# A change to a kernel

A Trainium2 kernel in raw Bass. Each change is traced through the code before it is run; then its result is given, and at the end why.

## The inputs

The reference program's inputs, by name, type and shape:

~~~text
L0_attn_x: float32 [4, 1024, 128]
L0_attn_wq: float32 [128, 128]
L0_attn_wk: float32 [128, 128]
L0_attn_wv: float32 [128, 128]
L0_attn_wo_w: float32 [128, 128]
L0_attn_wo_b: float32 [128]
L0_ffn_gate_w: float32 [128, 8]
L0_ffn_gate_b: float32 [8]
L0_ffn_w1: float32 [8, 128, 512]
L0_ffn_b1: float32 [8, 512]
L0_ffn_w2: float32 [8, 512, 128]
L0_ffn_b2: float32 [8, 128]
L1_attn_Wq: float32 [128, 128]
L1_attn_Wk: float32 [128, 128]
L1_attn_Wv: float32 [128, 128]
L1_attn_Wo: float32 [128, 128]
L1_ffn_w_gate: float32 [352, 128]
L1_ffn_w_up: float32 [352, 128]
L1_ffn_w_down: float32 [128, 352]
~~~

## The kernel

This version passes the check below. Parts that the changes do not touch are left out, as marked.

~~~python
import math
import struct
from contextlib import ExitStack
import concourse.bass as bass
from concourse import mybir
P = 128
HALF = 512
TH = HALF // P
DK = 8
G = 4
NG = 4
T = 8
NH = 2
E, FC = 8, 4
BLK = 16
NB = 4
PHASES = [(0, 0), (0, 1), (1, 0), (0, 2), (1, 1), (0, 3), (1, 2), (1, 3)]
PHASE_OF = {lb: p for p, lb in enumerate(PHASES)}
STEPS = [[(g, qh, kt) for qh in range(NH) for g in range(NG) for kt in range(T)],
         [(g, qh, kt) for qh in range(NH) for g in range(NG) for kt in range(TH * (qh + 1))]]
QUADS = [[(g, qt, kh) for qh in range(NH) for g in range(NG) for qt in range(TH * qh, TH * qh + TH)
          for kh in range(NH if layer == 0 else 1 + qh)] for layer in range(2)]
NT = 2 * T + E - 1
RING = 7
AHEAD = 12
LEAD = 26
W_STEPS, W_FIRST, X_STEPS = 12, 7, 4
POOL_STEPS = 8
class Plan:
    def __init__(self):
        self.slots = []
        self.start = []
        self.place = {}
        at = LEAD + AHEAD
        for layer, b in PHASES:
            self.start.append(at)
            at += len(STEPS[layer])
        self.end = at
        for p, (layer, b) in enumerate(PHASES):
            i = self.start[p]
            for s in STEPS[layer]:
                self.slot(i)["step"] = (p,) + s
                self.slot(i + 1)["pv"] = (p,) + s
                g, qh, kt = s
                if g % 2 and kt == self.kts(p, qh) - 1:
                    self.slot(i + 1)["out"] = (p, g // 2, qh)
                    self.force(i + 2, ("fin", p, g // 2, qh))
                i += 1
            i = self.start[p] - AHEAD
            for q in QUADS[layer]:
                self.slot(i)["quad"] = (p,) + q
                g, qt, kh = q
                if qt % TH == TH - 1 and kh == (NH - 1 if layer == 0 else qt // TH):
                    self.slot(i)["combine"] = (p, g, qt // TH)
                    self.force(i + 1, ("mtr", p, g, qt // TH))
                    self.slot(i + 2)["sp"].append(("rows", p, g, qt // TH))
                i += 1
        self.prepare(0, 0)
        self.weights(12)
        for b in range(2):
            self.slot(LEAD + AHEAD - 2 + 24 * b)["sp"].append(("zero", b))
        for p, (layer, b) in enumerate(PHASES):
            if layer == 0:
                self.finish(p)
                if p:
                    self.tiles(p)
            else:
                self.finish(p)
            if p + 1 < len(PHASES):
                if PHASES[p + 1][0] == 0:
                    self.prepare(p + 1, self.start[p] + 2 if p else self.gated[p] + 2 * T + 2)
                    if p == 0:
                        self.tiles(p)
                else:
                    lead = max(self.start[p], self.done[PHASE_OF[0, PHASES[p + 1][1]]]) + 1
                    self.prepare(p + 1, lead)
        self.number()
    def kts(self, p, qh):
        return T if PHASES[p][0] == 0 else TH * (qh + 1)
    def slot(self, i):
        while len(self.slots) <= i:
            self.slots.append(dict(step=None, pv=None, out=None, quad=None, combine=None, xs=[], act=[],
                                   late=[], pool=[], sp=[], small=[[] for _ in range(4)]))
        return self.slots[i]
    def force(self, i, event):
        self.slot(i)["xs"].append(event)
        return i
    def put(self, i, event, most=0):
        if not most:
            for k in range(3):
                if not self.slot(i + k)["xs"]:
                    return self.force(i + k, event)
            most = 2
        while len(self.slot(i)["xs"]) >= most:
            i += 1
        return self.force(i, event)
    def chain(self, key, i, steps, every=1):
        place = max(self.place.get(key, 0), 4 * i)
        at = []
        for e in steps:
            self.slot(place // 4)["small"][place % 4].append(e)
            at.append(place // 4)
            place += every
        self.place[key] = place
        return at
    done = {}
    def finish(self, p):
        layer, b = PHASES[p]
        for h in range(NH):
            i = self.start[p] + len([s for s in STEPS[layer] if s[1] <= h]) + 2
            if layer == 0:
                self.put(i - 12, ("cT", p, h))
            i = self.put(i, ("of", p, h))
            i = self.put(i + 1, ("fp", p, h))
        self.done[p] = max(self.done.get(p, 0), i + 1)
        if layer == 1:
            self.done[p] = max(self.done[p], self.ffn_done[p] + 1)
            self.slot(self.done[p])["sp"].append(("put", b))
        return i
    ffn_done = {}
    moved = 0
    def tiles(self, p):
        layer, b = PHASES[p]
        i = self.gated[p]
        for c in range(2 * T):
            self.slot(i + 1 + c)["pool"].append(("scatter", p, c))
        first = max(i + 3 + 2 * T, self.moved + 1)
        for n in range(2):
            self.slot(max(i + 1 + 2 * T, self.moved + 1))["sp"].append(("wt", p, n))
            self.slot(max(i + 2 + 2 * T, self.moved + 1))["sp"].append(("xs", p, n))
        to = {0: self.start[1] - 10, 1: self.start[3] - 4, 2: self.start[5] - 4, 3: self.start[6] - 8}[b]
        j = self.put(first, ("y", p, -1))
        self.slot(j + 1)["sp"].append(("xs", p, 2))
        for n in range(NT):
            i = max(j + 1, first + n * (to - first) // NT)
            j = self.put(i, ("unit", p, n), 0 if p else 2)
            j = self.put(j + 1, ("y", p, n), 0 if p else 2)
            self.slot(j + 1)["sp"].append(("ys", p, n))
            if n + 2 < NT:
                self.slot(j + 1)["sp"].append(("wt", p, n + 2))
            if n + 3 < NT:
                self.slot(j + 1)["sp"].append(("xs", p, n + 3))
        self.moved = j + 1
        i = j + 2
        for k in range(2):
            for t in range(T):
                i = max(i, j + 2)
                self.slot(i + t // 2)["pool"].append(("gather", p, k, t))
            i = self.chain("comb", i + T // 2 + 1, [("comb", p, k, h) for h in range(NH)], 2)[-1] + 1
        self.done[p] = max(self.done.get(p, 0), i + 1)
    gated = {}
    def weights(self, i):
        self.chain("w", i, [("wq", k) for k in range(W_FIRST)])
        self.place["w"] = 4 * self.start[0] + 8
        at = self.chain("w", 0, [("wq", k) for k in range(W_FIRST, W_STEPS)], 2)[-1]
        for m in range(3):
            at = self.put(at + 1, ("wT", m))
        self.slot(at + 1)["sp"].append(("ones",))
    def prepare(self, p, at):
        layer, b = PHASES[p]
        if layer == 0 and b:
            self.slot(max(0, at - 3))["sp"].append(("x", b))
        i = self.chain("ln", at, [("stats", p, t) for t in range(0, T, 2)]
                       + [("means", p, t) for t in range(0, T, TH)] + [("var", p)])[-1]
        self.slot(i)["pool"].append(("rstd", p))
        i = self.chain("ln", i + 1, [("norm", p, t) for t in range(0, T, 2)])[-1]
        for h in range(NH):
            i = self.put(i + 1, ("xT", p, h), 3)
        first = i
        for q in (1, 0):
            for h in range(NH):
                if layer == 0:
                    i = self.put(i + 1, ("pj", p, q, h, "a"), 3)
                    i = self.put(i, ("pj", p, q, h, "b"), 3)
                    if p:
                        self.slot(i)["pool"].append(("sum", p, q, h))
                        self.slot(i + 1)["pool"].append(("rem", p, q, h))
                    else:
                        self.slot(i + 1)["small"][3].append(("rem", p, q, h))
                    self.slot(i + 1)["act"].append(("hi", p, q, h))
                    self.slot(i + 1)["late"].append(("mid", p, q, h))
                else:
                    i = self.put(i + 1, ("pj", p, q, h, ""), 3)
                    self.slot(i + 1)["act"].append(("mid", p, q, h))
                self.slot(i + 2)["pool"].append(("lo", p, q, h))
                if q == 0 or h:
                    self.slot(i + (3 if p or q or not h else 10))["sp"].append(("store", p, q, h))
        for h in range(NH):
            for g in range(NG):
                self.slot(i + (6, 8 if p else 11)[h] + g)["sp"].append(("load", p, h, g))
        if layer == 0:
            j = self.put(i + 1 if p else self.start[0] + 2, ("lg", p))
        for h in range(NH):
            i = self.put(i + 1, ("v", p, h))
        if layer == 0:
            j = self.chain("gate", j + 1, [("best", p, t) for t in range(0, T, 2)]
                           + [("which", p, t) for t in range(0, T, 2)] + [("diff", p)])[-1]
            self.slot(j)["late"].append(("gates", p))
            j = self.chain("gate", j + 1, [(k, p) for k in ("soft0", "soft1", "soft2", "hits", "scan", "weigh", "cw")])[-1]
            j = self.put(j + 1, ("rt", p))
            j = self.chain("gate", j + 1, [(k, p) for k in ("need", "round", "ends", "starts", "place", "own",
                                                            "posf", "pos", "past", "upto", "whose")])[-1]
            self.gated[p] = max(i, j)
        else:
            for h in range(NH):
                j = self.chain("fp4", first + 1, [("xq", p, h, k) for k in range(X_STEPS)])[-1]
                i = max(i, self.rounding(j + 1, ("xq", p, h)))
                i = self.put(i + 1, ("xqT", p, h))
            for t in range(T):
                i = self.put(i + 1, ("gu", p, t, 0))
                i = self.put(i, ("gu", p, t, 1))
                j = self.chain("fp4", i + 1, [("hq", p, t, k) for k in range(X_STEPS)])[-1]
                k = self.rounding(j + 1, ("hq", p, t))
                k = self.put(k + 1, ("turn", p, t))
                self.place["pool"] = max(self.place["pool"], k)
                self.ffn_done[p] = self.put(k + 1, ("down", p, t))
                i = max(i, j + 1)
    def rounding(self, i, what):
        i = max(i, self.place.get("pool", 0))
        self.slot(i)["late"].append(("abs",) + what)
        for k in range(0, POOL_STEPS, 2):
            i += 1
            self.slot(i)["pool"].append(("round",) + what + (k,))
        self.place["pool"] = i
        self.place["fp4"] = 4 * (i + 1)
        return i
    def number(self):
        self.steps, self.quads, self.outs, self.mtrs, self.combines, self.masks = {}, {}, {}, {}, {}, {}
        self.xs, self.by, self.fins, self.ring = {}, {}, {}, []
        self.parts, self.parts0, self.pools = {}, {}, {}
        self.at = {"E": {}, "M": {}, "X": {}}
        taken = {"A": 0, "D": 0}
        mid = 0
        for s in self.slots:
            if s["step"] is not None:
                self.steps[s["step"]] = len(self.steps)
                p, g, qh, kt = s["step"]
                if PHASES[p][0] == 1 and kt // TH == qh:
                    self.masks[s["step"]] = len(self.masks)
            if s["quad"] is not None:
                self.quads[s["quad"]] = len(self.quads)
            if s["out"] is not None:
                self.outs[s["out"]] = len(self.outs)
            if s["combine"] is not None:
                self.combines[s["combine"]] = len(self.combines)
            for j in range(4):
                for kind, key, n in (("E", s["step"], self.steps), ("M", s["quad"], self.quads)):
                    if key is not None:
                        k = 4 * n[key] + j
                        self.at[kind][k] = len(self.ring)
                        self.ring.append((kind, k))
            for e in s["xs"]:
                who = "D" if e[0] in ("pj", "lg", "rt", "mtr", "fin", "gu", "down", "fp") else "A"
                k = len(self.xs)
                self.xs[e] = k
                self.by[e] = (who, taken[who])
                taken[who] += 1
                self.at["X"][k] = len(self.ring)
                self.ring.append(("X", e))
                if e[0] == "fin":
                    self.fins[e[1:]] = len(self.fins)
                if e[0] == "mtr":
                    self.mtrs[e[1:]] = len(self.mtrs)
                if e[0] == "pj" and e[4] != "a":
                    self.parts[e[1:4]] = len(self.parts)
                    if e[4] == "b":
                        self.parts0[e[1:4]] = len(self.parts0)
            s["pool"].sort(key=lambda e: e[0] in ("scatter", "gather"))
            for e in s["pool"]:
                if e[0] == "round" and e[-1] == POOL_STEPS - 2:
                    self.pools[e[1:-1]] = len(self.pools)
    def bank(self, kind, k):
        return self.at[kind][k] % RING
PLAN = Plan()
def two_layer_block(nc, x, wqa0, wqb0, wka0, wkb0, wv0, wo0, gate_w, gate_b, w1, b1, w2, b2wo,
                    wq1, wk1, wv1, wo1, wg, wu, wd, rope_c, rope_s, ident_d, diag_d, expert_d, out,
                    scratch):
    f32, bf16, u32 = mybir.dt.float32, mybir.dt.bfloat16, mybir.dt.uint32
    ALU, ACT, X = mybir.AluOpType, mybir.ActivationFunctionType, mybir.AxisListType.X
    plan = PLAN
    B, S, D = x.shape
    H = NG * G
    F = w1.shape[2]
    F1 = wg.shape[0]
    FC1 = -(-F1 // P)
    FL = F1 - (FC1 - 1) * P
    SCALE = 1.0 / math.sqrt(DK)
    EPS = 1e-5
    VC = DK + 1
    VW = 3 * VC
    OW = 32
    MROW = 6 * DK
    ROWS = MROW + 2
    NEG = -1e30
    ONES = struct.unpack("f", struct.pack("I", 0x3F803F80))[0]
    NX = 3
    SPLIT, SHIFT = 2.0 ** 22 + 1.0, 1.5 * 2.0 ** 22
    WHOLE = 1.5 * 2.0 ** 23
    ctx = ExitStack()
    with ctx:
        def sb(name, shape, dt=f32):
            return ctx.enter_context(nc.sbuf_tensor(name, shape, dt))
        def ps(name, width):
            return ctx.enter_context(nc.psum_tensor(name, [P, width], f32))
        def sem(name):
            return ctx.enter_context(nc.semaphore(name))
        names = ["wqa0", "wqb0", "wka0", "wkb0", "wv0", "wo0", "wq1", "wk1", "wv1", "wo1"]
        W = {n: sb("s_" + n, [P, D]) for n in names}
# ... lines 309 to 335 left out
        stats = sb("stats", [P, T, 6])
        mv = sb("mv", [P, T, 2])
        var = sb("var", [P, T])
# ... lines 339 to 343 left out
        QX = [sb(f"QX{i}", [P, NH, H // 2, HALF], bf16) for i in range(2)]
        KX = [sb(f"KX{i}", [P, H // 2, S], bf16) for i in range(2)]
        VX = [sb(f"VX{i}", [P, T, H // 2 * VW]) for i in range(2)]
        PR = sb("PR", [P, 2, G * HALF])
# ... lines 348 to 367 left out
        before = sb("before", [P, E * 2 * T + E])
# ... lines 369 to 371 left out
        posf = sb("posf", [P, 2 * T])
        at = [sb(f"at{i}", [P, 2 * T], u32) for i in range(2)]
        past = sb("past", [P, NT, E])
        upto = sb("upto", [P, NT])
        whose = [sb(f"whose{i}", [P, NT], u32) for i in range(2)]
        cw = [sb(f"cw{i}", [P, T, E + 1]) for i in range(2)]
        cT = sb("cT", [E + 1, HALF])
# ... lines 379 to 382 left out
        hq = sb("hq", [P, F1])
        NBK = (2 * FC1 * D + F1) // BLK
# ... lines 385 to 387 left out
        xqT = sb("xqT", [P, S])
# ... lines 389 to 415 left out
        def keys(t, h, lo, hi, rows):
            r = 64 * (h % 2)
            return t[r:r + rows, h // 2, lo:hi]
        def queries(t, h, lo, hi, rows):
            r = 64 * (h % 2)
            return t[r:r + rows, lo // HALF, h // 2, lo % HALF:(hi - 1) % HALF + 1]
        xs = [nc.dram_tensor(f"rows_in{i}", (NT * P, D), f32, kind="Internal").ap() for i in range(2)]
        ys = [nc.dram_tensor(f"rows_out{i}", (NT * P, D), f32, kind="Internal").ap() for i in range(2)]
# ... lines 424 to 427 left out
        PARTS = ((0, 0, 1, 1, 0, 2), (0, 1, 0, 1, 2, 0))
# ... lines 429 to 434 left out
]
# ... lines 436 to 444 left out
        def tile(p, n):
            return NT * PHASES[p][1] + n
        def tile_before(N, k):
            return PHASE_OF[0, (N - k) // NT], (N - k) % NT
        def values(p, h, kt):
            g, j = h // G, h % G
            at_ = VW * (G * (g // 2) + j) + VC * (g % 2)
            return VX[p % 2][:, kt, at_:at_ + 2 * VC]
        def mm(dst, lhsT, rhs, start=True, stop=True, **kw):
            return nc.tensor.matmul(dst, lhsT, rhs, start=start, stop=stop, **kw)
        def turn(dst, src):
            return nc.tensor.transpose(dst, src, ident[0:src.shape[0], 0:src.shape[0]])
        def copy(dst, src):
            return nc.scalar.activation(dst, src, ACT.Copy)
        def flat(t, i):
            return t[:, TH * i:TH * i + TH, :].rearrange("p t d -> p (t d)")
        def blocks(t):
            return t.rearrange("p (n k) -> p n k", k=BLK)
        def wide(t, n):
            return t[:, 0:n // BLK].rearrange("p (n o) -> p n o", o=1).to_broadcast([P, n // BLK, BLK])
        def bank(e):
            return ring[plan.bank("X", plan.xs[e])]
        def filled(e):
            return plan.xs[e] + 1
        def freed(e):
            who, k = plan.by[e]
            return s_freed[who], k + 1
        def turned(N):
            return yx[(N + 1) % 2][:, D:D + P]
        def sums(n):
            return hid[n % 2][:, :] if n in (2, 3) else ra[:, n % 2, :]
        def left(n):
            return oT[n % 2][:, :] if n in (2, 3) else rb[:, n % 2, :]
        def quantized(w):
            if w[0] == "xq":
                return flat(xn[1], w[2]), flat(xn[1], w[2]), HALF
            return hs[:, :], hq[:, :], F1
        with nc.Block() as block:
            @block.sync
            def _(sp):
# ... lines 485 to 494 left out
                for dst, src in loads_d:
                    sp.dma_start(dst, src).then_inc(s_wD, 16)
                sp.wait_ge(s_wD, 16 * len(loads_d))
                for s in plan.slots:
                    for e in s["sp"]:
# ... lines 500 to 507 left out
                        if e[0] == "ones":
                            sp.wait_ge(s_x, filled(("wT", 2)))
                            for o in range(2):
                                r = 64 * o + MROW
# ... lines 512 to 522 left out
                        if e[0] == "load":
                            _, p, qh, g = e
                            if g == 0:
# ... lines 526 to 531 left out
                                if p >= 2:
                                    sp.wait_ge(s_e, 4 * (plan.steps[(p - 2,) + STEPS[PHASES[p - 2][0]][-1]] + 1))
                            hs_ = slice(G // 2 * g, G // 2 * g + G // 2)
                            for o in range(2):
# ... lines 536 to 542 left out
                        if e[0] == "rows":
                            _, p, g, qh = e
                            sp.wait_ge(*freed(("mtr", p, g, qh)))
                            for o in range(2):
                                for a in range(2):
# ... lines 548 to 552 left out
                        if e[0] == "wt":
# ... lines 554 to 557 left out
                            if N >= 2:
                                sp.wait_ge(*freed(("unit",) + tile_before(N, 2)))
                                sp.wait_ge(s_x, filled(("y",) + tile_before(N, 2)))
                            ex = sp.value_load(whose[b % 2][0:1, n:n + 1], min_val=0, max_val=E - 1)
# ... lines 562 to 567 left out
                        if e[0] == "xs":
# ... lines 569 to 571 left out
                            if N >= 2:
                                P_, n_ = tile_before(N, 2)
                                sp.wait_ge(s_x, filled(("y", P_, n_ - 1)))
                            sp.dma_start(xg[N % 2][:, :], xs[b % 2][P * n:P * n + P, :]).then_inc(s_xg[N % 2], 16)
                        if e[0] == "ys":
                            _, p, n = e
# ... lines 578 to 583 left out
                        if e[0] == "put":
                            b = e[1]
                            p = PHASE_OF[1, b]
                            sp.wait_ge(*freed(max([("fp", p, NH - 1), ("down", p, T - 1)], key=plan.xs.get)))
                            sp.dma_start(out_v[b], xr[b % NX][:, :, :]).then_inc(s_out[b], 16)
                for b in range(B):
                    sp.wait_ge(s_out[b], 16)
                for q in range(3):
                    sp.wait_ge(s_scr[q], 96 * len(PHASES))
                for g in range(NG):
                    sp.wait_ge(s_op[g], 64 * len(PHASES))
                    sp.wait_ge(s_oq[g], 32 * len(PHASES))
                sp.wait_ge(s_row, 64 * len(plan.mtrs))
                for i in range(2):
                    sp.wait_ge(s_ys[i], 16 * (NT * B // 2))
                    sp.wait_ge(s_wt[i], 48 * (NT * B // 2))
            @block.gpsimd
            def _(pool):
# ... lines 602 to 604 left out
                for i in range(2):
                    nc.gpsimd.memset(cw[i][:, :, :], 1.0).then_inc(s_pre, 1)
                nc.gpsimd.memset(KX[0][:, :, :].rearrange("p h n -> p (h n)").bitcast(f32), ONES).then_inc(s_pre, 1)
                def clear(i):
                    v3 = VX[i][:, :, :].rearrange("p t (n w) -> p (t n) w", w=VW)
                    nc.gpsimd.memset(v3[:, :, DK:VW:2 * VC], 1.0).then_inc(s_pre, 1)
                    nc.gpsimd.memset(v3[:, :, VC:2 * VC], 0.0).then_inc(s_pre, 1)
# ... lines 612 to 619 left out
                rounds = lows = 0
                def pace(s, late=False):
                    if s["pv"] is not None and not late:
                        pool.wait_ge(s_pv, plan.steps[s["pv"]] + 1)
                    elif s["quad"] is not None:
                        pool.wait_ge(s_mr, 4 * (plan.quads[s["quad"]] + 1))
                for s in plan.slots:
                    for e in s["pool"]:
                        if e[0] == "rstd":
                            p = e[1]
                            pool.wait_ge(s_var, p + 1)
                            nc.gpsimd.tensor_tensor(rstd[:, :], var[:, :], minus_half[:, :], ALU.pow).then_inc(s_rstd, 1)
                        if e[0] in ("sum", "rem", "lo"):
                            _, p, q, h = e
                            n = plan.parts[p, q, h]
                            half = slice(HALF * h, HALF * h + HALF)
                        if e[0] == "sum":
                            pool.wait_ge(*freed(("pj", p, q, h, "b")))
                            nc.gpsimd.tensor_tensor(sums(n), sums(n), left(n),
                                                    ALU.add).then_inc(s_sum, 1)
# ... lines 640 to 678 left out
                        if e[0] == "round":
# ... lines 680 to 683 left out
                            for k in (k0, k0 + 1):
# ... lines 685 to 687 left out
                                if k == 1:
                                    pool.wait_ge(s_pl, rounds)
                                    if w[0] == "hq" and w[2]:
                                        pool.wait_ge(s_x, filled(("turn", w[1], w[2] - 1)))
                                    ins = nc.gpsimd.tensor_scalar(dst, b_, SPLIT, None, ALU.mult)
                                if k in (2, 3):
# ... lines 694 to 711 left out
            def _(act):
                act.wait_ge(s_set, 1)
                copy(warm[:, :], minus_half[:, 0:1])
                def exps(s, js):
# ... lines 716 to 720 left out
                    if n >= 2:
                        act.wait_ge(s_pv, n - 1)
                    for j in js:
                        k = 4 * n + j
                        act.wait_ge(s_e, k + 1)
                        nc.scalar.activation(PR[:, n % 2, HALF * j + off:HALF * j + HALF],
                                             ring[plan.bank("E", k)][:, off:HALF], ACT.Exp,
                                             scale=SCALE).then_inc(s_ex, 1)
                for i, s in enumerate(plan.slots):
# ... lines 730 to 742 left out
                    for e in s["act"]:
# ... lines 744 to 746 left out
                        if e[0] == "hi":
                            if p:
                                act.wait_ge(s_scr[2 if q else h], 96 * p)
                            act.wait_ge(s_sum, plan.parts0[p, q, h] + 1)
                            copy(parts[:, q, 0, half], sums(n)).then_inc(s_hi, 1)
                        else:
                            act.wait_ge(*freed(("pj", p, q, h, "")))
                            copy(parts[:, q, 1, half], left(n)).then_inc(s_mid, 1)
                    exps(s, (2, 3))
                    for e in s["xs"]:
                        if plan.by[e][0] == "A" or (e[0] == "gu" and e[3] == 0) or (e[0] == "pj" and e[4] == ""):
                            act.wait_ge(s_x, filled(e))
                        src = bank(e)
                        if e[0] == "xT":
# ... lines 761 to 763 left out
                        if e[0] == "pj" and e[4] == "":
                            _, p, q, h, _ = e
                            if p:
                                act.wait_ge(s_scr[2 if q else h], 96 * p)
                            copy(parts[:, q, 0, HALF * h:HALF * h + HALF], src[:, :]).then_inc(s_hi, 1)
                        if e[0] == "v":
                            _, p, h = e
                            if p < 2:
                                act.wait_ge(s_pre, (6, 8)[p])
                            if p >= 2:
                                act.wait_ge(s_pv, plan.steps[(p - 2,) + STEPS[PHASES[p - 2][0]][-1]] + 1)
                            dst = VX[p % 2][:, TH * h:TH * h + TH, :].rearrange("p t (m j w) -> p (t m) j w", j=G, w=VW)
                            v4 = src[:, :].rearrange("p (u g j w) -> p u g j w", g=2, j=G, w=DK)
                            copy(dst[:, :, :, 0:DK], v4[:, :, 0])
                            copy(dst[:, :, :, 2 * VC:2 * VC + DK], v4[:, :, 1]).then_inc(s_freed["A"], 1)
                        if e[0] == "cT":
                            copy(cT[:, :], src[0:E + 1, :]).then_inc(s_freed["A"], 1)
                        if e[0] == "y":
                            N, n = tile(*e[1:]), e[2]
                            if N >= 2 and n >= 0:
                                act.wait_ge(s_ys[N % 2], 16 * (N // 2))
                            c = slice(D if n < 0 else 0, D if n == NT - 1 else D + P)
                            copy(yx[N % 2][:, c], src[:, c]).then_inc(s_freed["A"], 1)
                        if e[0] == "unit":
                            N = tile(*e[1:])
                            if N == 0:
                                act.wait_ge(s_rem, 4)
                            if N >= 2:
                                act.wait_ge(s_x, filled(("y",) + tile_before(N, 2)))
                            for fc in range(FC):
                                ins = nc.scalar.activation(hid[N % 2][:, P * fc:P * fc + P], src[:, P * fc:P * fc + P],
                                                           ACT.Relu, bias=b1r[N % 2][:, fc:fc + 1])
                            ins.then_inc(s_freed["A"], 1)
                        if e[0] == "xqT":
                            copy(xqT[:, HALF * e[2]:HALF * e[2] + HALF], src[:, :]).then_inc(s_freed["A"], 1)
                        if e[0] == "gu":
                            _, p, t, up = e
# ... lines 801 to 803 left out
                            if t or b:
                                was = (p, t - 1) if t else (PHASE_OF[1, b - 1], T - 1)
                                act.wait_ge(*freed(("gu",) + was + (0,)))
                            nc.scalar.activation(th[:, :], src[:, 0:F1], ACT.Tanh, scale=0.5).then_inc(s_th, 1)
                        if e[0] == "turn":
# ... lines 809 to 818 left out
                    for e in s["late"]:
                        if e[0] == "mid":
                            _, p, q, h = e
                            n = plan.parts[p, q, h]
                            act.wait_ge(s_rem, plan.parts0[p, q, h] + 1)
                            copy(parts[:, q, 1, HALF * h:HALF * h + HALF], left(n)).then_inc(s_mid, 1)
                        if e[0] == "gates":
                            act.wait_ge(s_dv, PHASES[e[1]][1] + 1)
                            nc.scalar.activation(ev[:, :], dv[:, :], ACT.Exp).then_inc(s_ev, 1)
                        if e[0] == "abs":
                            n = plan.pools[e[1:]]
                            width = quantized(e[1:])[2]
                            act.wait_ge(s_yq, n + 1)
                            nc.scalar.activation(bq[:, 0:width], yq[:, 0:width], ACT.Abs).then_inc(s_ab, 1)
            @block.tensor
            def _(pe):
                pe.wait_ge(s_wA, 16 * len(loads_a))
                def vacant(kind, k):
                    r = plan.at[kind][k] - RING
                    if r >= 0:
                        was, of = plan.ring[r]
                        if was == "E":
                            pe.wait_ge(s_ex, of + 1)
                        if was == "M":
                            pe.wait_ge(s_mr, of + 1)
                        if was == "X":
                            pe.wait_ge(*freed(of))
                def products(s, pair):
                    step, quad = s["step"], s["quad"]
# ... lines 848 to 881 left out
                for s in plan.slots:
# ... lines 883 to 904 left out
                    for e in s["xs"]:
# ... lines 906 to 912 left out
                        if e[0] == "pj":
                            _, p, q, h, part = e
                            layer, b = PHASES[p]
                            pe.wait_ge(*freed(("xT", p, h)))
                            if layer:
                                pe.wait_ge(s_wD, 16 * len(loads_d))
                            src = flip
                            ins = mm(dst[:, :], W["w" + "qk"[q] + part + str(layer)][:, :],
                                     src[:, HALF * h:HALF * h + HALF])
                        if e[0] == "lg":
                            p = e[1]
                            pe.wait_ge(s_wB, 16 * len(loads_b))
                            pe.wait_ge(*freed(("xT", p, NH - 1)))
                            for t in range(T):
                                ins = mm(dst[:, E * t:E * t + E], flip[:, P * t:P * t + P], gw[:, :])
                        if e[0] == "v":
                            _, p, h = e
                            layer, b = PHASES[p]
                            pe.wait_ge(s_wB, 16 * len(loads_b))
                            src = flip
                            for t in range(TH):
# ... lines 934 to 950 left out
                        if e[0] == "unit":
                            N = tile(*e[1:])
# ... lines 953 to 956 left out
                        if e[0] == "y":
# ... lines 958 to 961 left out
                            if n >= 0:
                                pe.wait_ge(*freed(("unit",) + e[1:]))
                                for fc in range(FC):
                                    ins = mm(dst[:, 0:D], hid[N % 2][:, P * fc:P * fc + P],
# ... lines 966 to 976 left out
                        if e[0] == "of":
                            _, p, h = e
                            pe.wait_ge(*freed(("fin", p, NG // 2 - 1, h)))
                            for t in range(TH):
                                ins = turn(dst[:, P * t:P * t + P], otok[:, t, :])
                        if e[0] == "fp":
                            _, p, h = e
                            layer = PHASES[p][0]
                            pe.wait_ge(*freed(("of", p, h)))
                            if layer == 0:
                                pe.wait_ge(s_wC, 16 * len(loads_c))
                                pe.wait_ge(*freed(("cT", p, h)))
                            for t in range(TH):
                                ins = mm(dst[:, P * t:P * t + P], ofT[:, P * t:P * t + P], W["wo" + str(layer)][:, :],
# ... lines 991 to 993 left out
                        if e[0] == "xqT":
                            _, p, h = e
                            pe.wait_ge(s_rd, plan.pools["xq", p, h] + 1)
                            for t in range(TH):
                                ins = turn(dst[:, P * t:P * t + P], xn[1][:, TH * h + t, :])
                        if e[0] == "gu":
                            _, p, t, up = e
                            pe.wait_ge(*freed(("xqT", p, NH - 1)))
                            ins = mm(dst[:, 0:F1], xqT[:, P * t:P * t + P], (wgT, wuT)[up][:, :])
                        if e[0] == "turn":
                            _, p, t = e
                            pe.wait_ge(s_rd, plan.pools["hq", p, t] + 1)
                            for c in range(FC1):
                                w = min(P, F1 - P * c)
                                ins = turn(dst[0:w, P * c:P * c + P], hq[:, P * c:P * c + w])
                        if e[0] == "down":
                            _, p, t = e
                            pe.wait_ge(*freed(("turn", p, t)))
                            for c in range(FC1):
                                w = min(P, F1 - P * c)
# ... lines 1014 to 1026 left out
            def _(dve):
# ... lines 1028 to 1030 left out
                def own():
                    if counted:
                        dve.wait_ge(s_dve, counted)
                def count(ins):
                    nonlocal counted
                    counted += 1
                    ins.then_inc(s_dve, 1)
                def link(ins):
                    count(ins)
                    own()
# ... lines 1041 to 1086 left out
                ROUTING = ("soft0", "soft1", "soft2", "hits", "scan", "need", "round", "ends", "starts", "place", "own",
                           "posf", "pos", "past", "upto", "whose", "weigh", "cw")
                def small_step(e):
# ... lines 1090 to 1104 left out
                    if kind == "var":
                        own()
                        v.tensor_scalar(var[:, :], mv[:, :, 1], EPS, None, ALU.add).then_inc(s_var, 1)
                    if kind == "norm":
                        dve.wait_ge(s_rstd, p + 1)
                        if e[2] == 0 and b:
                            was = PHASE_OF[layer, b - 1]
                            dve.wait_ge(s_x, filled((("xT", "xqT")[layer], was, NH - 1)))
                            if layer == 0:
                                dve.wait_ge(s_sc[b - 1], 16 * 2 * T)
# ... lines 1115 to 1139 left out
                    if kind == "hits":
# ... lines 1141 to 1144 left out
                        if b:
                            dve.wait_ge(s_x, filled(("rt", PHASE_OF[0, b - 1])))
                        own()
                        for i in range(2):
# ... lines 1149 to 1197 left out
                    if kind == "whose":
                        own()
                        if b >= 2:
                            last = tile(PHASE_OF[0, b - 2], NT - 1)
                            for N in (last - 1, last):
                                dve.wait_ge(s_wt[N % 2], 48 * (N // 2 + 1))
                        v.tensor_scalar(whose[b % 2][:, :], upto[:, :], E - 1.0, None, ALU.min).then_inc(s_pos, 1)
                    if kind == "weigh":
                        own()
                        count(v.tensor_tensor(
                            past[:, :, :].rearrange("p n e -> p (n e)")[:, 0:P].rearrange("p (e c) -> p e c", e=E), hit[:, :].rearrange("p (e c) -> p e c", e=E),
                            pr[b % 2][:, :, :].rearrange("p i t -> p (i t)").rearrange("p (o c) -> p o c", o=1
                                                                                   ).to_broadcast([P, E, 2 * T]),
                            ALU.mult))
                    if kind == "cw":
                        own()
                        if b >= 2:
                            dve.wait_ge(s_x, filled(("cT", PHASE_OF[0, b - 2], NH - 1)))
                        w4 = past[:, :, :].rearrange("p n e -> p (n e)")[:, 0:P].rearrange("p (e i t) -> p i t e", e=E, i=2)
                        v.tensor_tensor(cw[b % 2][:, :, 0:E], w4[:, 0], w4[:, 1], ALU.add).then_inc(s_cw, 1)
                    if kind == "comb":
                        _, p, i, h = e
                        b = PHASES[p][1]
                        if h == 0:
                            dve.wait_ge(s_yg[i], 16 * T * (b + 1))
                            dve.wait_ge(s_xn, T * (p + 1))
                        own()
                        for t in range(TH * h, TH * h + TH):
                            ins = v.scalar_tensor_tensor(xr[b % NX][:, t, :], yg[:, D * t:D * t + D], pr[b % 2][:, i, t:t + 1],
                                                         xr[b % NX][:, t, :], ALU.mult, ALU.add)
                            if t == T - 1:
                                ins.then_inc(s_comb, 1)
                                dve.wait_ge(s_comb, 2 * b + i + 1)
                            else:
                                count(ins)
                    if kind == "rem":
                        _, p, q, h = e
                        n = plan.parts[p, q, h]
                        dve.wait_ge(s_hi, n + 1)
                        v.tensor_tensor(left(n), sums(n), parts[:, q, 0, HALF * h:HALF * h + HALF],
                                        ALU.subtract).then_inc(s_rem, 1)
                    if kind == "wq":
                        own()
                        if e[1] == 0:
                            dve.wait_ge(s_raw, 16 * len(loads_raw))
                        ins = weight_step(e[1])
                        if e[1] == W_STEPS - 1:
                            ins.then_inc(s_wq, 1)
                        else:
                            count(ins)
                    if kind in ("xq", "hq"):
                        w, k = e[:-1], e[-1]
                        n = plan.pools[w]
                        src, _, width = quantized(w)
                        nb = width // BLK
# ... lines 1253 to 1266 left out
                        if k == 3:
                            if kind == "xq":
                                dve.wait_ge(s_x, filled(("xT",) + w[1:]))
                            v.scalar_tensor_tensor(blocks(yq[:, 0:width]), blocks(src), 1.0 - 2.0 ** -22,
                                                   wide(ri, width), ALU.mult, ALU.mult).then_inc(s_yq, 1)
                for s in plan.slots:
# ... lines 1273 to 1286 left out
                    for e in s["xs"]:
# ... lines 1288 to 1316 left out
                        if e[0] == "fin":
# ... lines 1318 to 1320 left out
                            if g == 0 and (p or qh):
                                dve.wait_ge(s_x, filled(("of", p if qh else p - 1, 1 - qh)))
                            for i in range(2):
                                dst = otok[:, :, G * DK * (2 * g + i):G * DK * (2 * g + i) + G * DK]
# ... lines 1325 to 1327 left out
                        if e[0] == "gu":
# ... lines 1329 to 1331 left out
                            else:
                                dve.wait_ge(s_th, T * PHASES[p][1] + t + 1)
                                dve.wait_ge(s_yq, plan.pools["hq", p, t])
                                ins = v.scalar_tensor_tensor(hs[:, :], th[:, :], 1.0, src[:, 0:F1], ALU.add, ALU.mult)
                        if e[0] in ("down", "fp"):
# ... lines 1337 to 1342 left out
                            ins = v.tensor_tensor(dst, dst, src[:, 0:D] if e[0] == "down" else src[:, :], ALU.add)
# ... lines 1344 to 1351 left out
def kernel(**inputs):
# ... lines 1353 to 1356 left out
    D, S, E = 128, 1024, 8
    turned = lambda w: np.ascontiguousarray(w.T)
    twice = lambda w, i: turned(np.concatenate([w[i::2], w[i::2]], axis=0))
    pos = np.arange(S, dtype=np.float32)[:, None]
# ... lines 1361 to 1386 left out
    for name, v in arrays.items():
        v = arrays[name] = np.ascontiguousarray(v)
        args.append(nc.dram_tensor("in_" + name, v.shape, mybir.dt.from_np(v.dtype), kind="ExternalInput").ap())
    out = nc.dram_tensor("out_0", a["L0_attn_x"].shape, mybir.dt.float32, kind="ExternalOutput").ap()
    scratch = nc.dram_tensor("scratch", (2, 2, 16, 6, 8, S), mybir.dt.bfloat16, kind="Internal").ap()
# ... lines 1392 to 1395 left out
~~~

## The check

Each version is built for the chip and then run in the instruction-level simulator with its race detector on. The run must end, and the outputs must be finite and agree with the reference within bounds. A version can fail by a data race, a semaphore race, a deadlock, NaN or inf, wrong values, a read of memory that it has not written, or a refusal by the build. The simulator fills memory that was never written with NaN and refuses most reads of bytes that still belong to an earlier tile.

## Change 1, to the kernel above

~~~diff
--- before.py
+++ after.py
@@ -26,6 +26,11 @@
 LEAD = 26
 W_STEPS, W_FIRST, X_STEPS = 12, 7, 4
 POOL_STEPS = 8
+ON_VECTOR = ("pj", "lg", "rt", "mtr", "fin", "gu", "down", "fp")
+HEAVY = {"unit": 24, "y": 6, "turn": 11, "xT": 10, "v": 11, "cT": 10, "xqT": 10, "of": 10, "wT": 10,
+         "pj": 11, "mtr": 8, "fin": 15, "gu": 8, "down": 5, "fp": 11, "lg": 5, "rt": 5}
+SMALL = {"stats": 9, "means": 10, "norm": 12, "best": 5, "which": 8, "hits": 7, "comb": 12, "rem": 11, "wq": 15,
+         "xq": 9, "hq": 6}
 class Plan:
     def __init__(self):
         self.slots = []
@@ -82,22 +87,31 @@
             self.slots.append(dict(step=None, pv=None, out=None, quad=None, combine=None, xs=[], act=[],
                                    late=[], pool=[], sp=[], small=[[] for _ in range(4)]))
         return self.slots[i]
+    def busy(self, i, who):
+        s = self.slot(i)
+        xs = sum(HEAVY[e[0]] for e in s["xs"] if (e[0] in ON_VECTOR) == (who == "D"))
+        return xs + (sum(SMALL.get(e[0], 3) for q in s["small"] for e in q) if who == "D" else
+                     6 * (len(s["act"]) + len(s["late"])) + (10 if s["out"] else 0))
     def force(self, i, event):
         self.slot(i)["xs"].append(event)
         return i
     def put(self, i, event, most=0):
         if not most:
-            for k in range(3):
-                if not self.slot(i + k)["xs"]:
-                    return self.force(i + k, event)
+            who = "D" if event[0] in ON_VECTOR else "A"
+            for room in (14, 99):
+                for k in range(3):
+                    if not self.slot(i + k)["xs"] and self.busy(i + k, who) + min(HEAVY[event[0]], room) <= room:
+                        return self.force(i + k, event)
             most = 2
         while len(self.slot(i)["xs"]) >= most:
             i += 1
         return self.force(i, event)
-    def chain(self, key, i, steps, every=1):
+    def chain(self, key, i, steps, every=1, room=0):
         place = max(self.place.get(key, 0), 4 * i)
         at = []
         for e in steps:
+            while room and self.busy(place // 4, "D") and self.busy(place // 4, "D") + SMALL.get(e[0], 3) > room:
+                place = 4 * (place // 4 + 1)
             self.slot(place // 4)["small"][place % 4].append(e)
             at.append(place // 4)
             place += every
@@ -146,7 +160,7 @@
             for t in range(T):
                 i = max(i, j + 2)
                 self.slot(i + t // 2)["pool"].append(("gather", p, k, t))
-            i = self.chain("comb", i + T // 2 + 1, [("comb", p, k, h) for h in range(NH)], 2)[-1] + 1
+            i = self.chain("comb", i + T // 2 + 1, [("comb", p, k, h) for h in range(T // 2)])[-1] + 1
         self.done[p] = max(self.done.get(p, 0), i + 1)
     gated = {}
     def weights(self, i):
@@ -160,10 +174,11 @@
         layer, b = PHASES[p]
         if layer == 0 and b:
             self.slot(max(0, at - 3))["sp"].append(("x", b))
+        room = 0 if p in (0, 2) else 16
         i = self.chain("ln", at, [("stats", p, t) for t in range(0, T, 2)]
-                       + [("means", p, t) for t in range(0, T, TH)] + [("var", p)])[-1]
+                       + [("means", p, t) for t in range(0, T, TH)] + [("var", p)], 1, room)[-1]
         self.slot(i)["pool"].append(("rstd", p))
-        i = self.chain("ln", i + 1, [("norm", p, t) for t in range(0, T, 2)])[-1]
+        i = self.chain("ln", i + 1, [("norm", p, t) for t in range(0, T, 2)], 1, room)[-1]
         for h in range(NH):
             i = self.put(i + 1, ("xT", p, h), 3)
         first = i
@@ -194,22 +209,23 @@
             i = self.put(i + 1, ("v", p, h))
         if layer == 0:
             j = self.chain("gate", j + 1, [("best", p, t) for t in range(0, T, 2)]
-                           + [("which", p, t) for t in range(0, T, 2)] + [("diff", p)])[-1]
+                           + [("which", p, t) for t in range(0, T, 2)] + [("diff", p)], 1, room)[-1]
             self.slot(j)["late"].append(("gates", p))
-            j = self.chain("gate", j + 1, [(k, p) for k in ("soft0", "soft1", "soft2", "hits", "scan", "weigh", "cw")])[-1]
+            j = self.chain("gate", j + 1, [(k, p) for k in ("soft0", "soft1", "soft2", "hits", "scan", "weigh", "cw")],
+                           1, room)[-1]
             j = self.put(j + 1, ("rt", p))
             j = self.chain("gate", j + 1, [(k, p) for k in ("need", "round", "ends", "starts", "place", "own",
-                                                            "posf", "pos", "past", "upto", "whose")])[-1]
+                                                            "posf", "pos", "past", "upto", "whose")], 1, room)[-1]
             self.gated[p] = max(i, j)
         else:
             for h in range(NH):
-                j = self.chain("fp4", first + 1, [("xq", p, h, k) for k in range(X_STEPS)])[-1]
+                j = self.chain("fp4", first + 1, [("xq", p, h, k) for k in range(X_STEPS)], 1, room)[-1]
                 i = max(i, self.rounding(j + 1, ("xq", p, h)))
                 i = self.put(i + 1, ("xqT", p, h))
             for t in range(T):
                 i = self.put(i + 1, ("gu", p, t, 0))
                 i = self.put(i, ("gu", p, t, 1))
-                j = self.chain("fp4", i + 1, [("hq", p, t, k) for k in range(X_STEPS)])[-1]
+                j = self.chain("fp4", i + 1, [("hq", p, t, k) for k in range(X_STEPS)], 1, 16 if p < 7 else 0)[-1]
                 k = self.rounding(j + 1, ("hq", p, t))
                 k = self.put(k + 1, ("turn", p, t))
                 self.place["pool"] = max(self.place["pool"], k)
@@ -250,7 +266,7 @@
                         self.at[kind][k] = len(self.ring)
                         self.ring.append((kind, k))
             for e in s["xs"]:
-                who = "D" if e[0] in ("pj", "lg", "rt", "mtr", "fin", "gu", "down", "fp") else "A"
+                who = "D" if e[0] in ON_VECTOR else "A"
                 k = len(self.xs)
                 self.xs[e] = k
                 self.by[e] = (who, taken[who])
@@ -1222,7 +1238,7 @@
                             dve.wait_ge(s_yg[i], 16 * T * (b + 1))
                             dve.wait_ge(s_xn, T * (p + 1))
                         own()
-                        for t in range(TH * h, TH * h + TH):
+                        for t in (2 * h, 2 * h + 1):
                             ins = v.scalar_tensor_tensor(xr[b % NX][:, t, :], yg[:, D * t:D * t + D], pr[b % 2][:, i, t:t + 1],
                                                          xr[b % NX][:, t, :], ALU.mult, ALU.add)
                             if t == T - 1:
~~~

### Trace

1. Hunks in order.
 - New tables `ON_VECTOR`, `HEAVY`, `SMALL`, the last two holding costs only.
 - `busy(i, who)` sums the costs in a slot. `put` with `most=0` now prefers a slot of cost at most 14 among three. `chain` gains `room` and skips to later slots.
 - `comb` goes from 2 chain steps at `every=2` to T//2 = 4 steps at `every=1`. The body covers `t in (2 * h, 2 * h + 1)` on xr, yg, pr and s_comb.
 - `prepare` sets `room = 0 if p in (0, 2) else 16` for the ln, gate and fp4 chains; the hq chain uses 16 if p < 7.
 - `who` in `number` uses `ON_VECTOR`.
 No buffer shape changes. Slot order on all queues changes, and with it the PSUM ring.

2. Names. Every event kind given to `put` (cT, of, fp, y, unit, wT, xT, pj, v, lg, rt, xqT, gu, turn, down) and the forced fin and mtr have a `HEAVY` key, so `busy` raises no KeyError. `ON_VECTOR` equals the old tuple. `chain`'s while loop ends, because an empty slot has `busy` 0.

3. comb. Does h = 0..3 cover t = 0..7 once each? The pairs are 0,1; 2,3; 4,5; 6,7. Only h = 3 reaches t == T-1 = 7, so s_comb still rises once per (p, i), and `dve.wait_ge(s_comb, 2 * b + i + 1)` matches. The yg wait sits at h == 0, which comes first in the chain. This closes.

4. Does a slower chain push a load past its user? Layer 0 has 2*4*8 = 64 steps and 64 quads. start[0] = 26+12 = 38 and start[1] = 102. Phase 0 quads fill slots 26..89, and phase 1 quads begin at 102-12 = 90. The combines of phase 0 fall at 33, 41, ..., 89. The last is combine (0, 3, 1) at 89, which gives mtr at 90 and `("rows", 0, 3, 1)` in the sp list of slot 91. fin events sit at 55, 71, 87, 103.

5. gated[0], with room 0. The ln chain takes slots 0, 1, 2, xT 3 and 4, pj 5..8. v goes to 10 and 11, since slot 9 has one act and one late entry, 12 + 11 > 14. lg is put at start[0]+2 = 40, cost 5, and lands there. best is in 41, which in 42, diff in 43. soft0 to hits are in 44, scan, weigh and cw in 45. rt goes to 46. need to whose, 11 places from 47, end in 49. gated[0] = 49.

6. finish(0) runs before prepare(1): cT at 60, of at 72, fp at 73 (cost 11 on D), then cT 92, of 104, fp 105. prepare(1) starts at gated[0] + 2*8 + 2 = 67, with room 16.

7. The ln chain of p = 1, by hand.
 - stats cost 9, and 9+9 = 18 > 16, so one per slot: 67, 68, 69, 70.
 - means cost 10. Slot 70 gives 19, slot 71 holds fin 15 and gives 25, slot 72 is empty on D: first means at 72.
 - Second means: 72 gives 20, 73 (fp 11) gives 21, 74 (mtr 8) gives 18, so 75. var, 10+3 = 13, also 75.
 - norm cost 12, one per slot: 76, 77, 78, 79.
 - xT at 80 and 81. pj pairs at 82 (with mtr there, three entries, allowed), 83, 84, 85. i = 85.
 In the version before, the same chain took 67, 68, 69, with xT 70, 71 and pj 72..75, so i = 75.

8. Loads: `self.slot(i + (6, 8 if p else 11)[h] + g)`. Formerly `("load", 1, 0, 0)` was in slot 81, nine slots before the first phase 1 quad. Now it is in slot 91. The sp list of slot 91 already holds `("rows", 0, 3, 1)`, appended in the constructor, and nothing sorts `sp`. So the sync queue reaches rows first and waits at `sp.wait_ge(*freed(("mtr", p, g, qh)))` for mtr (0, 3, 1).

9. Can mtr (0, 3, 1) be freed before the phase 1 load? It is the first xs entry of slot 90, forced by the constructor. Slot 90 also holds a phase 0 step (38..101) and the quad (1, 0, 0, 0). `number` gives ring places in the order E0 M0 E1 M1 E2 M2 E3 M3, then the X entry. With RING = 7, index 8 minus 7 is index 1, M0 of the phase 1 quad. For M, `vacant` does `pe.wait_ge(s_mr, of + 1)`. So the bank of mtr (0, 3, 1) is free only after the vector engine has reduced M0 of the first phase 1 quad.

10. What does that quad read? It reads phase 1 queries and keys from QX[1] and KX[1]. The load event of p = 1, qh = 0, g = 0 brings them; the final waits on s_op and s_oq show per-g load counts for every phase. The wait in `products` is left out, but either the tensor engine waits for the load or it reads memory without its data. With the load semaphores per g present, the former is what the passing code needs. Only SP issues these loads, behind rows.

11. The cycle: SP rows (0, 3, 1) waits for mtr (0, 3, 1) freed. mtr waits for s_mr of the first phase 1 quad. That quad waits for load (1, 0, 0). The load is behind rows on SP. Could it be broken by issue order within slot 90? No: the ring wait of step 9 holds even were the tensor queue to issue xs first. Could the load be issued elsewhere? Only the sync block handles "load". Formerly rows of slot 91 followed the load of slot 81, so no cycle existed.

12. Remaining places. wT shifts to 44, 45, 47, since `gates` is in late of 43 (6+10 > 14), and `ones` to 48; both lie far before slot 90. Later phases with room 16 face similar delay, but the stop in phase 0 comes first. Tanh, hq and xq reuse waits are explicit and independent of these costs.

13. Weighing. The cycle rests on compile-time slot numbers and in-order queues, not on timing, and is met while phase 0 still runs. No earlier race appears in the printed lines. One unseen piece is the quad's load wait in `products`. The forecast is a deadlock around slots 90 and 91.

Verdict before the run: it deadlocks (chance of passing: 7 in 100).

### Result

The version deadlocked.

~~~text
DeadlockException: Deadlock detected!
simulate(): machine quiescent with 13 timeline(s) still parked — deadlock:
  Core 0: PE waits for SP, SP waits for DVE, DVE waits for PE.
  Core 0: PE is stuck at I-12254 (EventSemaphore, just before kernel.py:470): s_op0 (Sem138) is 64 and must be >= 128. SP I-476 (DMACopy, kernel.py:554) would add 16, but comes 6 instructions after I-468, where SP is stuck; 27 more instructions would add to it.
  Core 0: SP is stuck at I-468 (DMACopy, kernel.py:566): s_xD (Sem122) is 30 and must be >= 31. DVE I-24768 (TensorCopy, kernel.py:1332) would add 1, but comes 7 instructions after I-24756, where DVE is stuck; 233 more instructions would add to it.
  Core 0: DVE is stuck at I-24756 (TensorReduce,
~~~

## Trying a fix

Steps 7 to 11 hold and name this fault: `room` 16 in the `ln` chain moves `("load", 1, 0, 0)` from slot 81 to 91, behind `("rows", 0, 3, 1)`. PE wants s_op0 at 128, SP wants s_xD at 31, and mtr (0, 3, 1) is the 31st D entry. The DVE line is cut.

~~~diff
--- before.py
+++ after.py
@@ -176,8 +176,9 @@
             self.slot(max(0, at - 3))["sp"].append(("x", b))
         room = 0 if p in (0, 2) else 16
+        ease = 16 if p in (4, 6) else 0
         i = self.chain("ln", at, [("stats", p, t) for t in range(0, T, 2)]
-                       + [("means", p, t) for t in range(0, T, TH)] + [("var", p)], 1, room)[-1]
+                       + [("means", p, t) for t in range(0, T, TH)] + [("var", p)], 1, ease)[-1]
         self.slot(i)["pool"].append(("rstd", p))
-        i = self.chain("ln", i + 1, [("norm", p, t) for t in range(0, T, 2)], 1, room)[-1]
+        i = self.chain("ln", i + 1, [("norm", p, t) for t in range(0, T, 2)], 1, ease)[-1]
         for h in range(NH):
             i = self.put(i + 1, ("xT", p, h), 3)
~~~

Phase 1 again has `ln` in slots 67 to 69, i = 75 and its first load in 81, before rows in 91. Phases 3 and 5 leave about 34 slots before their first quads and phase 7 fewer, too few beside the `hq` work, so they get the packed chain too. Phases 4 and 6 keep `room`, with about 43 slots. The gate and `fp4` chains stay spread. The risk is an order conflict in a later phase that the first stop hid. Chance of passing: 66 in 100.

The patched version passed the check.

The pass confirms that packing the phase 1 `ln` chain again removes the deadlock; the patched version was not run on a chip. It cures the order itself and gives up the `ln` spreading in phases 1, 3, 5 and 7. For phases 3, 5 and 7, "too few beside the `hq` work" was an estimate that no run tested alone. Starting `prepare` earlier might absorb the same delay, but the norm steps of phase 1 would still wait for the scatters of phase 0.

## Why change 1 failed

The deciding rule, from code and message, is that no queue passes its own stuck wait. Before the change, the first phase 1 load stood ten slots ahead of the rows copy, so SP issued it first; nothing but that distance protected the order, since `sp` is not sorted. A chip would hang too: the Trainium skill's page on debugging hangs names unsatisfiable semaphore waits as a cause.

The trace in hindsight. Steps 7 to 11 decided it, and the recount gives the same slots. Step 7 stopped before lg of phase 1 in slot 86, which the count of 31 needs. Step 10 rested on the left-out `products` and inferred the load wait; the message settles it. Step 12's "Later phases with room 16 face similar delay" was not run alone: the patched version keeps `room` 16 in the `ln` chains of phases 4 and 6 and passes, but it packs those of 3, 5 and 7. Step 12's remark on reuse waits rests partly on left-out lines.

To carry over. When a change to a compile-time schedule delays a load on an in-order queue, look at every wait that now stands before it on that queue, and check whether such a wait needs, through the PSUM ring or through the order of another queue, work that the load feeds.
